# A change to a kernel

A Trainium2 kernel in raw Bass. Each change is traced through the code before it is run; then its result is given, and at the end why.

## The inputs

The reference program's inputs, by name, type and shape:

~~~text
x: float32 [1, 256, 256]
ctx_768: float32 [1, 4096, 192]
mask_1x1xSxS2_bk0: bool [1, 1, 256, 4096]
L0_xattn_ln_gamma: float32 [256]
L0_xattn_ln_beta: float32 [256]
L0_xattn_Wq: float32 [256, 1024]
L0_xattn_Wkv: float32 [192, 2048]
L0_xattn_Wo: float32 [1024, 256]
L0_xattn_bo: float32 [256]
L0_attn_Wqkv_w: float32 [768, 256]
L0_attn_Wqkv_b: float32 [768]
L0_attn_proj: float32 [24, 16]
L0_attn_out_w: float32 [256, 256]
L0_attn_out_b: float32 [256]
L0_ffn_w_q: float32 [2048, 256]
L0_ffn_keys: float32 [8, 64, 2, 128]
L0_ffn_expert_down: float32 [4096, 256]
L0_ffn_expert_up: float32 [4096, 256]
L0_ffn_norm_w: float32 [256]
L1_xattn_Wq: float32 [256, 256]
L1_xattn_bq: float32 [256]
L1_xattn_Wk: float32 [192, 256]
L1_xattn_bk: float32 [256]
L1_xattn_Wv: float32 [192, 256]
L1_xattn_bv: float32 [256]
L1_attn_wq: float32 [256, 256]
L1_attn_bq: float32 [256]
L1_attn_wk: float32 [256, 256]
L1_attn_bk: float32 [256]
L1_attn_wv: float32 [256, 256]
L1_attn_bv: float32 [256]
L1_attn_wo: float32 [256, 256]
L1_attn_bo: float32 [256]
L1_ffn_W_gate_router: float32 [256, 8]
L1_ffn_expert_bias: float32 [8]
L1_ffn_Wg: float32 [8, 256, 192]
L1_ffn_Wu: float32 [8, 256, 192]
L1_ffn_Wd: float32 [8, 192, 256]
L1_ffn_Wg_s: float32 [256, 192]
L1_ffn_Wu_s: float32 [256, 192]
L1_ffn_Wd_s: float32 [192, 256]
~~~

## The kernel

This version passes the check below. Parts that the changes do not touch are left out, as marked.

~~~python
from contextlib import ExitStack
# ... lines 2 to 11 stand in the diff
U8 = mybir.dt.uint8
P = 128
T = 256
TT = T // P
D = 256
DC = D // P
CD = 192
S2 = 4096
BLK = 512
NBLK = S2 // BLK
KT_PER = BLK // P
XH, XD = 16, 64
MASKED = -1e30
LH, LM = 16, 24
EXPERTS = 4096
ET = EXPERTS // P
EH, NK = 8, 64
GS = 16
FF, MOE = 192, 8
FALL = (MOE + 1) * FF
FT = (FALL + P - 1) // P
# ... lines 33 to 35 left out
ROWS = ["L0_xattn_bo", "L0_attn_v_b", "L0_attn_out_b", "L1_attn_bv", "L1_attn_bo"]
class Chain:
    def __init__(self, eng, sem):
        self.eng, self.sem, self.n = eng, sem, 0
    def __call__(self, ins):
        self.n += 1
        ins.then_inc(self.sem, 1)
        self.eng.wait_ge(self.sem, self.n)
def build(nc, a, out):
# ... lines 45 to 55 stand in the diff
        xnT = sb("xnT", [P, DC, T])
# ... lines 57 to 63 left out
        rows = sb("rows", [1, len(ROWS) * D])
# ... lines 65 to 67 left out
        def row(name):
# ... lines 69 to 76 stand in the diff
        o_acc = region_g[:, 0:2048].rearrange("p (t n) -> p t n", t=TT)
        prob = region_g[:, 2048:4096].rearrange("p (b t k) -> p b t k", b=2, t=TT)
        probT = region_g[:, 4096:6144].rearrange("p (b t k) -> p b t k", b=2, t=TT)
        mask_w = region_g[:, 6144:8192]
# ... lines 81 to 88 stand in the diff
        proj = region_u[:, 3072:3200]
        minus_half = region_u[:, 3200:3328]
        band = region_u[:, 3328:3840].rearrange("p (t k) -> p t k", t=TT)
        mixT = region_u[:, 3840:4224]
        def part(region, at, size):
            return region[:, at:at + size]
        q2T = part(region_a, 0, 1024).rearrange("p (c n) -> p c n", c=4)
        k2T = part(region_a, 1024, 1024).rearrange("p (c n) -> p c n", c=4)
# ... lines 97 to 100 left out
        fqT = part(region_a, 6144, 1024).rearrange("p (c n) -> p c n", c=4)
# ... lines 102 to 111 left out
        k2_diag = part(region_a, 8192, 4096).rearrange("p (c g n) -> p c g n", c=4, g=4)
        fq_diag = part(region_a, 0, 4096).rearrange("p (c g n) -> p c g n", c=4, g=4)
# ... lines 114 to 121 stand in the diff
        hidden = region_g[:, :].rearrange("p (h t) -> p h t", h=ET)
        hot_lo = part(region_a, 0, GS * P).bitcast(BF16).rearrange("p (b l s) -> p b l s", b=2, s=GS)
        hot_hi = part(region_a, 2048, 3 * GS * ET).bitcast(BF16).rearrange("p (b w h s) -> p b w h s", b=2, w=3, s=GS)
# ... lines 125 to 128 left out
        iota = part(region_a, 5120, P)
# ... lines 130 to 141 left out
        expert = part(region_a, 3072, P).rearrange("p (t k) -> p t k", t=TT)
# ... lines 143 to 149 stand in the diff
        wv4b = part(qT_flat, 1154, D)[0:CD - P + 1]
        ctxT_a = region_d[:, 0:S2]
        ctxT_b = region_d[0:CD - P + 1, S2:2 * S2]
        ctx_rows = part(region_a, 8192, S2 // P * CD).rearrange("p (k d) -> p k d", k=S2 // P)
# ... lines 154 to 168 left out
        w5 = wo[:, :, :].rearrange("p c n -> p (c n)").rearrange("p (w c n) -> p w c n", w=4, c=DC)
# ... lines 170 to 175 left out
        keep5 = part(region_g, 6016, 512).rearrange("p (t n) -> p t n", t=TT)
        fill5 = part(region_g, 6528, 512).rearrange("p (t n) -> p t n", t=TT)
        wg6 = part(region_u, 0, DC * FALL).rearrange("p (c n) -> p c n", c=DC)
        wu6 = part(region_u, DC * FALL, DC * FALL).rearrange("p (c n) -> p c n", c=DC)
        wd6 = part(region_a, 0, FT * D).rearrange("p (m n) -> p m n", m=FT)
        owner6 = part(region_a, FT * D, FALL)[0:MOE + 1]
        wr6 = part(region_a, FT * D + FALL, DC * MOE).rearrange("p (c n) -> p c n", c=DC)
        ebias6 = part(region_a, FT * D + FALL + 16, MOE)
        iota6 = part(region_a, FT * D + FALL + 24, MOE)
# ... lines 185 to 195 left out
        nm2 = sb("nm2", [P, TT, LH])
# ... lines 197 to 203 stand in the diff
        any_q = sb("any_q", [P, TT])
# ... lines 205 to 209 left out
        nm_blk = sb("nm_blk", [P, XH, TT])
        nm_new = sb("nm_new", [P, XH, TT])
# ... lines 212 to 215 left out
        x_in, weights_in, mask_in, small_in, wkv_in, wo_in = (
            sem(n) for n in ("x_in", "weights_in", "mask_in", "small_in", "wkv_in", "wo_in"))
        ctx_landed, ctx_free = sem("ctx_landed"), sem("ctx_free")
        dve_step, act_step = sem("dve_step"), sem("act_step")
        consts_set = sem("consts_set")
# ... lines 221 to 228 stand in the diff
            sem(n) for n in ("pT_psum", "pT_ready0", "pT_ready1", "o_psum", "o_added"))
        l_scaled, run_kept = sem("l_scaled"), sem("run_kept")
        o_normed, oT_psum, oT_ready, y_psum, x_ready = (
            sem(n) for n in ("o_normed", "oT_psum", "oT_ready", "y_psum", "x_ready"))
        var_ready, rstd_ready = sem("var_ready"), sem("rstd_ready")
        stored = sem("stored")
        late_w_in, ctxT_in, ctx_rows_in, masks5_in, moe_in, moe_small_in = (
            sem(n) for n in ("late_w_in", "ctxT_in", "ctx_rows_in", "masks5_in", "moe_in", "moe_small_in"))
        q4_psum, q4_ready, qk4_psum, qk4_ready = (
            sem(n) for n in ("q4_psum", "q4_ready", "qk4_psum", "qk4_ready"))
# ... lines 239 to 250 left out
        up_in = sem("up_in")
        sim_in, experts_in, wsim_psum, wsim_ready, iota_in = (
            sem(n) for n in ("sim_in", "experts_in", "wsim_psum", "wsim_ready", "iota_in"))
        sim_psum, down_psum, gelu_ready, chosen_ready, chosenT_psum = (
            sem(n) for n in ("sim_psum", "down_psum", "gelu_ready", "chosen_ready", "chosenT_psum"))
# ... lines 256 to 258 left out
        qk2_psum, q2_ready, k2_ready, v2_psum, v2_ready = (
            sem(n) for n in ("qk2_psum", "q2_ready", "k2_ready", "v2_psum", "v2_ready"))
        fq_psum, fk_psum, k_maxed, k_stab_ready, fq_arg, fk_arg, fq_ready, fk_ready = (
            sem(n) for n in ("fq_psum", "fk_psum", "k_maxed", "k_stab_ready", "fq_arg", "fk_arg", "fq_ready", "fk_ready"))
        k2_diag_zero, k2_diag_in, fq_diag_zero, fq_diag_in, pvT_ready, hvT_ready, turned_psum = (
            sem(n) for n in ("k2_diag_zero", "k2_diag_in", "fq_diag_zero", "fq_diag_in", "pvT_ready", "hvT_ready",
                             "turned_psum"))
        s2_psum, s2_ready, p2_ready, p2T_psum, p2T_ready, pv2_psum = (
            sem(n) for n in ("s2_psum", "s2_ready", "p2_ready", "p2T_psum", "p2T_ready", "pv2_psum"))
        fT_psum, fqT_ready, fkT_ready, mix_psum, mix_ready, hv_psum = (
            sem(n) for n in ("fT_psum", "fqT_ready", "fkT_ready", "mix_psum", "mix_ready", "hv_psum"))
# ... lines 270 to 282 left out
        def layer_norm(dve, step, src, dst, after=None):
# ... lines 284 to 325 left out
        def _(sp):
# ... lines 327 to 329 left out
            sp.dma_start(ident[:, :], a["ident"]).then_inc(small_in, 16)
# ... lines 331 to 333 left out
            sp.dma_start(rows[:, :], a["rows"]).then_inc(small_in, 16)
            sp.dma_start(wq, a["Wq"].rearrange("(c p) n -> p c n", p=P)).then_inc(weights_in, 16)
# ... lines 336 to 342 stand in the diff
            for dst, name in ((proj, "proj"), (minus_half, "minus_half"), (mixT, "mixT"), (qk_bias[:, :], "qk_bias")):
                sp.dma_start(dst, a[name]).then_inc(lin_in, 16)
            sp.dma_start(band, a["band"].rearrange("p (t k) -> p t k", t=TT)).then_inc(lin_in, 16)
            sp.wait_ge(range_set, 1)
            first = sp.value_load(rng_i[0:1, 0:1], min_val=0, max_val=NBLK - 1)
# ... lines 348 to 404 stand in the diff
                             start=True, stop=True).then_inc(blocks_counted, 1)
# ... lines 406 to 408 left out
            for m in range(8):
                dst = bank[2 + m // 2][:, (m % 2) * T:(m % 2 + 1) * T]
# ... lines 411 to 416 left out
            for c in range(DC):
                for g in range(2 * EH):
                    if g == 0 and c == 0:
                        pe.wait_ge(range_set, 1)
                    mm = nc.tensor.matmul(bank[(0, 1, 6, 7)[2 * c + g // EH]][:, (g % EH) * NK:(g % EH + 1) * NK],
                                          lhsT=w_q3[:, g, c * P:(c + 1) * P], rhs=keysT[:, g * NK:(g + 1) * NK],
# ... lines 423 to 429 stand in the diff
            pe.wait_ge(q_ready, 4)
# ... lines 431 to 466 stand in the diff
                        pe.wait_ge(prob_ready, 2 * base + (2 * h + t + 1))
# ... lines 468 to 500 left out
            for t in range(TT):
                dst = bank[4][:, t * D:(t + 1) * D]
                nc.tensor.matmul(dst, lhsT=ones[0:1, :], rhs=row("L0_xattn_bo"), start=True, stop=False)
                for c in range(8):
# ... lines 505 to 510 stand in the diff
            for m in range(8):
# ... lines 512 to 517 left out
            for t in range(TT):
                dst = bank[6][:, t * D:(t + 1) * D]
# ... lines 520 to 612 left out
            mixed_values(3)
# ... lines 614 to 619 stand in the diff
                for half in range(2):
                    for c in range(DC):
                        mm = nc.tensor.matmul(bank[2 + 2 * t + half][:, :], lhsT=xnT[:, c, t * P:(t + 1) * P],
# ... lines 623 to 625 left out
            pe.wait_ge(experts_in, 32)
# ... lines 627 to 641 left out
            with pe.Fori(0, P // GS // 2) as i:
                two = pe.snap(i * 2)
                for g in range(2):
                    pe.wait_ge(hot_ready, two + (g + 1))
                    pe.wait_ge(hidden_ready, two + (g + 1))
                    for t in range(TT):
                        own = slice(64 * t, 64 * t + 64)
# ... lines 649 to 654 left out
            pe.wait_ge(gelu_ready, ET // 2)
            pe.wait_ge(hidden_ready, 2 + P // GS)
            pe.wait_ge(up_in, 32)
            for t in range(TT):
                for e in range(ET):
# ... lines 660 to 665 stand in the diff
            for m in range(DC):
                for c in range(DC):
                    mm = nc.tensor.matmul(bank[2][:, m * T:(m + 1) * T], lhsT=wq4[:, c, m * P:(m + 1) * P],
# ... lines 669 to 725 left out
            for t in range(TT):
                nc.tensor.matmul(bank[2][:, t * D:(t + 1) * D], lhsT=o4T_a[:, t * P:(t + 1) * P], rhs=wv4a,
                                 start=True, stop=False)
# ... lines 729 to 734 stand in the diff
                for m in range(DC):
                    for c in range(DC):
                        mm = nc.tensor.matmul(bank[3 + w][:, m * T:(m + 1) * T], lhsT=w5[:, w, c, m * P:(m + 1) * P],
                                              rhs=xnT[:, c, :], start=c == 0, stop=c == DC - 1)
                mm.then_inc(qkv5_psum, 1)
            for t in range(TT):
                dst = bank[5][:, t * D:(t + 1) * D]
# ... lines 742 to 760 left out
            for t in range(TT):
                for j in range(TT):
                    mm = nc.tensor.matmul(bank[1][:, t * D:(t + 1) * D],
                                          lhsT=p5T[:, (2 * t + j) * P:(2 * t + j + 1) * P], rhs=v5[:, j, :],
# ... lines 765 to 770 stand in the diff
            for t in range(TT):
                for c in range(DC):
                    mm = nc.tensor.matmul(bank[2][:, t * MOE:(t + 1) * MOE], lhsT=xnT[:, c, t * P:(t + 1) * P],
                                          rhs=wr6[:, c, :], start=c == 0, stop=c == DC - 1)
            mm.then_inc(router_psum, 1)
            pe.wait_ge(moe_in, 64)
# ... lines 777 to 812 left out
        def _(act):
# ... lines 814 to 817 left out
            nc.scalar.activation(xnT[:, 0, :], bank[1][:, 0:T], ACT.Identity, bias=column("L0_xattn_ln_beta", 0),
                                 scale=column("L0_xattn_ln_gamma", 0)).then_inc(xnT_ready, 1)
            for j in range(4):
# ... lines 821 to 826 stand in the diff
                base = act.snap(i * XH)
# ... lines 828 to 841 stand in the diff
                def copy_pT(h):
# ... lines 843 to 845 left out
                    nc.scalar.copy(probT[:, h % 2, 1, :], bank[5][:, :]).then_inc(pT_ready1, 1)
# ... lines 847 to 851 left out
            for j in range(0, 4, 2):
# ... lines 853 to 858 stand in the diff
            for m in range(4):
                act.wait_ge(qk2_psum, 3 + m // 2)
                ins = nc.scalar.activation(k2T[:, m, :], bank[4 + m // 2][:, (m % 2) * T:(m % 2 + 1) * T], ACT.Identity,
                                           bias=qk_bias[:, 4 + m:5 + m], scale=0.5).then_inc(k2_ready, 1)
            act.wait_ge(k2_ready, 4)
            nc.scalar.activation(k2sq, k2T, ACT.Square).then_inc(k2_ready, 1)
# ... lines 865 to 891 left out
            nc.scalar.copy(pvT[:, 2:4, :], two_chunks(3)).then_inc(pvT_ready, 1)
# ... lines 893 to 897 left out
            nc.scalar.activation(stat[:, 1], stat[:, 0], ACT.Exp, scale=-1.0).then_inc(gap_exp, 1)
            for k in range(2):
                act.wait_ge(hv_psum, 2 * k + 2)
# ... lines 901 to 906 stand in the diff
            nc.scalar.activation(xnT[:, 0, :], bank[0][:, 0:T], ACT.Copy, scale=column("L0_ffn_norm_w", 0)
                                 ).then_inc(xnT_ready, 1)
            for b in range(ET // 2):
                act.wait_ge(down_psum, b + 1)
# ... lines 911 to 916 stand in the diff
            act.wait_ge(qk4_psum, 1)
            nc.scalar.copy(qk_a, bank[3][:, 0:T]).then_inc(qk4_ready, 1)
# ... lines 919 to 929 left out
            def copy_p4T(u):
# ... lines 931 to 933 left out
                nc.scalar.copy(p4T[:, u % 2, 0:512], bank[4][:, :]).then_inc(p4T_ready0, 1)
            for u in range(UNITS + 1):
                if u < UNITS:
                    exps4(u)
                if u >= 1:
# ... lines 939 to 944 stand in the diff
            act.wait_ge(qkv5_psum, 2)
            for m in range(DC):
                nc.scalar.activation(k5T[:, m, :], bank[4][:, m * T:(m + 1) * T], ACT.Identity,
                                     bias=column("L1_attn_bk", m)).then_inc(qkv5_ready, 1)
            for t in range(TT):
                act.wait_ge(s5_ready, t + 1)
                nc.scalar.activation(p5[:, t, :], s5[:, t, :], ACT.Exp, scale=-1.0, bias=nm4_new[:, t:t + 1],
# ... lines 952 to 957 stand in the diff
            act.wait_ge(router_psum, 1)
            nc.scalar.activation(r6[:, 0, :, 0:MOE], bank[2][:, 0:TT * MOE].rearrange("p (t e) -> p t e", t=TT),
                                 ACT.Exp, scale=-1.0).then_inc(router_exp, 1)
# ... lines 961 to 967 left out
        def _(dve):
            step = Chain(dve, dve_step)
            nc.vector.memset(ones[:, :], 1.0).then_inc(consts_set, 1)
            nc.vector.memset(nm_run[:, :, :], -2 * MASKED).then_inc(consts_set, 1)
# ... lines 972 to 978 stand in the diff
# ... lines 979 to 983 left out
            nc.vector.tensor_reduce(any_q[:, :], seen[:, :, :], AX.X, ALU.max).then_inc(blocks_seen, 1)
            dve.wait_ge(xnT_psum, 1)
            nc.vector.tensor_scalar(xnT[:, 1, :], bank[7][:, 0:T], column("L0_xattn_ln_gamma", 1), column("L0_xattn_ln_beta", 1),
                                    ALU.mult, ALU.add).then_inc(xnT_ready, 1)
# ... lines 988 to 997 left out
            step(nc.vector.tensor_reduce(r[5][:, 1:2], r[4], AX.X, ALU.max))
            step(nc.vector.tensor_scalar(r[6][:, 0:1], r[5][:, 0:1], float(NBLK), float(NBLK - 1), ALU.add, ALU.min))
# ... lines 1000 to 1028 stand in the diff
                                            ALU.min).then_inc(nm_ready, 1)
                    dve.wait_ge(nm_ready, base + (h + 1))
                    nc.vector.tensor_tensor(m_diff[:, h, :], nm_new[:, h, :], nm_run[:, h, :],
                                            ALU.subtract).then_inc(diff_ready, 1)
# ... lines 1033 to 1067 left out
            ins.then_inc(o_normed, 1)
# ... lines 1069 to 1072 left out
            dve.wait_ge(y_psum, 1)
# ... lines 1074 to 1079 stand in the diff
            nc.vector.memset(part(region_a, 4096, 2048), 0.0)
# ... lines 1081 to 1084 left out
            for m in range(4):
                dve.wait_ge(qk2_psum, 1 + m // 2)
                nc.vector.tensor_scalar(q2T[:, m, :], bank[2 + m // 2][:, (m % 2) * T:(m % 2 + 1) * T], 0.5,
                                        qk_bias[:, m:m + 1], ALU.mult, ALU.add).then_inc(q2_ready, 1)
# ... lines 1089 to 1166 left out
            dve.wait_ge(y_psum, 2)
# ... lines 1168 to 1173 stand in the diff
                                                     accum_out=mv[:, t, 1:2])
# ... lines 1175 to 1252 left out
            def weigh(g, n, at):
                dve.wait_ge(mixw_psum, n)
                for t in range(TT):
                    own = hidden[:, :, bass.ds(at + t * P, GS)]
# ... lines 1257 to 1270 left out
            dve.wait_ge(y_psum, 3)
# ... lines 1272 to 1277 stand in the diff
            nc.vector.memset(o4T_b[CD - P:CD - P + 1], 1.0).then_inc(ones4_set, 1)
            nc.vector.memset(nm4_run[:, :], 3e38)
# ... lines 1280 to 1334 left out
            nc.vector.tensor_copy(o4T_b[0:CD - P], bank[1][0:CD - P, 0:T]).then_inc(o4T_ready, 1)
            dve.wait_ge(y_psum, 4)
# ... lines 1337 to 1342 stand in the diff
            dve.wait_ge(qkv5_psum, 1)
            for m in range(DC):
                nc.vector.tensor_scalar(q5T[:, m, :], bank[3][:, m * T:(m + 1) * T], column("L1_attn_bq", m),
                                        D ** -0.5, ALU.add, ALU.mult).then_inc(qkv5_ready, 1)
            dve.wait_ge(qkv5_psum, 3)
            nc.vector.tensor_copy(v5, bank[5][:, :].rearrange("p (t n) -> p t n", t=TT)).then_inc(v5_ready, 1)
            dve.wait_ge(masks5_in, 32)
            for t in range(TT):
                dve.wait_ge(s5_psum, t + 1)
                step(nc.vector.tensor_tensor(s5[:, t], bank[6 + t][:, 0:T], keep5[:, t], ALU.mult))
                nc.vector.tensor_tensor_reduce(s5[:, t], s5[:, t], fill5[:, t], -1.0, 3e38, ALU.add, ALU.min,
                                               accum_out=nm4_new[:, t:t + 1]).then_inc(s5_ready, 1)
# ... lines 1355 to 1363 left out
            dve.wait_ge(y_psum, 5)
# ... lines 1365 to 1370 stand in the diff
            dve.wait_ge(xnT_psum, 6)
# ... lines 1372 to 1408 left out
            for t in range(TT):
                ins = nc.vector.tensor_tensor(x_res[:, t], x_res[:, t], bank[(7, 0)[t]][:, 0:D], ALU.add)
# ... lines 1411 to 1416 stand in the diff
            nc.gpsimd.partition_all_reduce(k_stab[:, :], k_max[:, :], P, bass.bass_isa.ReduceOp.max
                                           ).then_inc(k_stab_ready, 1)
            pool.wait_ge(fk_psum, 2)
            nc.gpsimd.memset(part(region_a, 2048, 2048), 0.0).then_inc(fq_diag_zero, 1)
            pool.wait_ge(s2_psum, LH)
            pool.wait_ge(k2_diag_in, 64)
            nc.gpsimd.memset(part(region_a, 0, 2048), 0.0).then_inc(fq_diag_zero, 1)
# ... lines 1424 to 1459 left out
        "keep5": by_tile(key > query + 1), "fill5": by_tile(np.where(key > query + 1, 0, -1e9)),
        "owner6": (np.arange(FALL)[None] // FF == np.arange(MOE + 1)[:, None]).astype(np.float32),
        "iota": np.tile(np.arange(P, dtype=np.float32), (P, 1)),
# ... lines 1463 to 1481 left out
~~~

## The check

Each version is built for the chip and then run in the instruction-level simulator with its race detector on. The run must end, and the outputs must be finite and agree with the reference within bounds. A version can fail by a data race, a semaphore race, a deadlock, NaN or inf, wrong values, a read of memory that it has not written, or a refusal by the build. The simulator fills memory that was never written with NaN and refuses most reads of bytes that still belong to an earlier tile.

## Change 1, to the kernel above

~~~diff
--- before.py
+++ after.py
@@ -2,10 +2,12 @@
 import numpy as np
 import concourse.bass as bass
 from concourse import mybir
+STAGES = 6
 ACT = mybir.ActivationFunctionType
 ALU = mybir.AluOpType
 AX = mybir.AxisListType
 F32 = mybir.dt.float32
+F32R = mybir.dt.float32r
 BF16 = mybir.dt.bfloat16
 U32 = mybir.dt.uint32
 I32 = mybir.dt.int32
@@ -45,11 +47,13 @@
     with ExitStack() as ctx:
         def sb(name, shape, dt=F32):
             return ctx.enter_context(nc.sbuf_tensor(name, shape, dt))
+        def at_end(name, shape, back):
+            return nc.alloc_sbuf_tensor_at(name, shape, F32R, offset=nc.sbuf_base - 4 * back)
         def sem(name):
             return ctx.enter_context(nc.semaphore(name))
         bank = [ctx.enter_context(nc.psum_tensor(f"bank{i}", [P, 512], F32)) for i in range(8)]
         ident = sb("ident", [P, P])
-        ident_h = sb("ident_h", [P, P], BF16)
+        turns = sb("turns", [P, XH])
         ones = sb("ones", [P, P])
         x_res = sb("x_res", [P, TT, D])
         xn = sb("xn", [P, TT, D])
@@ -69,8 +73,13 @@
             k = ROWS.index(name) * D
             return rows[0:1, k:k + D]
         region_a = sb("region_a", [P, 14336])
+        keys_in_a = at_end("keys_in_a", [P, 8 * BLK], 14336)
+        wkv_parts = at_end("wkv_parts", [P, 2048], 14336 - 8192 - 2048)
         region_g = sb("region_g", [P, 8192])
-        kT = region_a[:, 0:4096].rearrange("p (m k) -> p m k", m=8)
+        def keys_of(h):
+            if h < 8:
+                return keys_in_a[:, h * BLK:(h + 1) * BLK]
+            return keys_in_u[:, (h - 8) * BLK:(h - 7) * BLK] if h < XH - 1 else keys_in_qT[:, :]
         v_blk = region_a[:, 4096:8192].rearrange("p (t n) -> p t n", t=KT_PER)
         wkv = region_a[:, 8192:12288].rearrange("p (c n) -> p c n", c=2)
         wq = region_a[:, 12288:14336].rearrange("p (c n) -> p c n", c=2)
@@ -81,8 +90,14 @@
         oT = region_g[:, 2048:4096].rearrange("p (c n) -> p c n", c=8)
         wo = sb("wo", [P, 8, D])
         qT = sb("qT", [P, 8, T])
+        keys_in_qT = at_end("keys_in_qT", [P, BLK], 8 * T)
+        qT_flat = qT[:, :, :].rearrange("p m q -> p (m q)")
         region_u = sb("region_u", [P, 8192])
+        keys_in_u = at_end("keys_in_u", [P, 7 * BLK], 8192 - 4224)
         region_d = sb("region_d", [P, 8192])
+        q_parts = at_end("q_parts", [P, 2, 8, 2, T], 8192)
+        q_upper, q_rest = q_parts[:, 0], q_parts[:, 1]
+        wkv_upper = at_end("wkv_upper", [P, 2048], 8192)[64:128]
         wqk2 = region_u[:, 0:2048].rearrange("p (c n) -> p c n", c=DC)
         wv2 = region_u[:, 2048:2560].rearrange("p (c n) -> p c n", c=DC)
         wo2 = region_u[:, 2560:3072].rearrange("p (c n) -> p c n", c=DC)
@@ -114,8 +129,9 @@
         att = part(region_g, 4160, TT * D).rearrange("p (t h d) -> p t h d", t=TT, h=LH)
         att_flat = part(region_g, 4160, TT * D).rearrange("p (t n) -> p t n", t=TT)
         attT = sb("attT", [P, DC, T])
-        w_q3 = part(region_d, 0, 4096).rearrange("p (g d) -> p g d", g=2 * EH)
-        keysT = part(region_d, 4096, 1024)
+        ctx_b_upper = at_end("ctx_b_upper", [P, BLK], DC * T)
+        w_q3 = part(region_a, 0, 4096).rearrange("p (g d) -> p g d", g=2 * EH)
+        keysT = part(region_u, 4224, 1024)
         downT = region_d[:, :].rearrange("p (c e) -> p c e", c=DC)
         up = region_u[:, :].rearrange("p (h d) -> p h d", h=ET)
         w_sim = sb("w_sim", [P, DC, 2 * EH * NK])
@@ -143,7 +159,6 @@
         expert_i = part(region_a, 3200, P).bitcast(U32).rearrange("p (t k) -> p t k", t=TT)
         split_i = part(region_a, 3328, 2 * P).bitcast(U32).rearrange("p (s t k) -> p s t k", s=2, t=TT)
         chosen = part(region_a, 3584, 3 * P).rearrange("p (s n) -> p s n", s=3)
-        qT_flat = qT[:, :, :].rearrange("p m q -> p (m q)")
         wq4 = part(qT_flat, 0, 512).rearrange("p (c n) -> p c n", c=DC)
         wk4T = part(qT_flat, 512, 2 * (CD + 1)).rearrange("p (c n) -> p c n", c=DC)
         wv4a = part(qT_flat, 898, D)
@@ -197,7 +212,8 @@
         sum2 = sb("sum2", [P, TT, LH])
         stat = sb("stat", [P, 4, TT, LH])
         ctx_a = sb("ctx_a", [P, BLK])
-        ctx_b = sb("ctx_b", [CD - P, BLK])
+        ctx_b = sb("ctx_b", [P, BLK])
+        ctx_b_rest = at_end("ctx_b_rest", [P, BLK], BLK)
         bias_h = sb("bias_h", [P, TT, BLK], BF16)
         seen = sb("seen", [P, TT, NBLK])
         is_row = sb("is_row", [P, TT])
@@ -221,8 +237,11 @@
         blocks_seen, blocks_counted, range_set = sem("blocks_seen"), sem("blocks_counted"), sem("range_set")
         xn_ready, xnT_psum, xnT_ready = sem("xn_ready"), sem("xnT_psum"), sem("xnT_ready")
         q_psum, q_ready = sem("q_psum"), sem("q_ready")
-        bias_ready, k_psum, v_psum, k_ready, v_ready = (
-            sem(n) for n in ("bias_ready", "k_psum", "v_psum", "k_ready", "v_ready"))
+        wkv_split, ctx_split, q_split, q_twice, k_upper_set, k_split, ctx_upper_set = (
+            sem(n) for n in ("wkv_split", "ctx_split", "q_split", "q_twice", "k_upper_set", "k_split",
+                             "ctx_upper_set"))
+        bias_ready, k_psum, v_psum, v_ready = (
+            sem(n) for n in ("bias_ready", "k_psum", "v_psum", "v_ready"))
         s_ready, nm_blk_ready, nm_ready, diff_ready, prob_ready, alpha_ready = (
             sem(n) for n in ("s_ready", "nm_blk_ready", "nm_ready", "diff_ready", "prob_ready", "alpha_ready"))
         pT_psum, pT_ready0, pT_ready1, o_psum, o_added = (
@@ -336,7 +355,8 @@
             sp.dma_start(w_q3, a["w_q"].rearrange("(g p) d -> p g d", p=P)).then_inc(sim_in, 16)
             sp.dma_start(keysT, a["keysT"]).then_inc(sim_in, 16)
             sp.dma_start(wkv[:, 0, :], a["Wkv"][0:P]).then_inc(wkv_in, 16)
-            sp.dma_start(wkv[0:CD - P, 1, :], a["Wkv"][P:CD]).then_inc(wkv_in, 16)
+            for k in range(2):
+                sp.dma_start(wkv[64 * k:64 * k + 64, 1, :], a["Wkv"][P:CD]).then_inc(wkv_in, 16)
             sp.dma_start(wo[:, :, :], a["Wo"].rearrange("(c p) n -> p c n", p=P)).then_inc(wo_in, 16)
             for dst, name in ((wqk2, "wqk2"), (wv2, "wv2"), (wo2, "wo2")):
                 sp.dma_start(dst, a[name].rearrange("(c p) n -> p c n", p=P)).then_inc(lin_in, 16)
@@ -348,57 +368,65 @@
             n_blocks = sp.value_load(rng_i[0:1, 1:2], min_val=1, max_val=NBLK)
             def load_block(b):
                 sp.dma_start(ctx_a[:, :], a["ctxT"][0:P, bass.ds(b * BLK, BLK)]).then_inc(ctx_landed, 16)
-                sp.dma_start(ctx_b[:, :], a["ctxT"][P:CD, bass.ds(b * BLK, BLK)]).then_inc(ctx_landed, 16)
+                for k in range(2):
+                    sp.dma_start(ctx_b[64 * k:64 * k + 64, :], a["ctxT"][P:CD, bass.ds(b * BLK, BLK)]
+                                 ).then_inc(ctx_landed, 16)
             with sp.Fori(0, n_blocks) as i:
                 sp.wait_ge(ctx_free, i + 1)
                 load_block(within(sp, first + i))
-            sp.wait_ge(wsim_psum, 4)
-            for c in range(DC):
-                sp.dma_start(downT[:, c], a["downT"][c * P:(c + 1) * P]).then_inc(experts_in, 16)
-            sp.wait_ge(k2_diag_zero, 1)
-            sp.wait_ge(k2_ready, 4)
-            for g in range(4):
-                own = slice(32 * g, 32 * g + 32)
-                sp.dma_start(k2_diag[own, :, g, :], k2T[own, :, :]).then_inc(k2_diag_in, 16)
-            sp.wait_ge(fq_diag_zero, 2)
-            sp.wait_ge(fqT_ready, 2)
-            for g in range(4):
-                own = slice(32 * g, 32 * g + LM)
-                sp.dma_start(fq_diag[own, :, g, :], fqT[own, :, :]).then_inc(fq_diag_in, 16)
-            sp.wait_ge(x_ready, 2)
-            sp.dma_start(iota, a["iota"]).then_inc(iota_in, 16)
-            for c in range(2):
-                sp.dma_start(up[:, c * 16:(c + 1) * 16], a["up"].rearrange("(h l) d -> l h d", l=P)[:, c * 16:(c + 1) * 16]
-                             ).then_inc(up_in, 16)
-            sp.dma_start(wq4, a["wq4"].rearrange("(c p) n -> p c n", p=P)).then_inc(late_w_in, 16)
-            sp.dma_start(wk4T, a["wk4T"].rearrange("(c p) n -> p c n", p=P)).then_inc(late_w_in, 16)
-            sp.dma_start(wv4a, a["wv4"][0:P]).then_inc(late_w_in, 16)
-            sp.dma_start(wv4b, a["wv4"][P:CD + 1]).then_inc(late_w_in, 16)
-            sp.dma_start(ctx_rows, a["ctx"].rearrange("(k p) d -> p k d", p=P)).then_inc(ctx_rows_in, 16)
-            sp.wait_ge(down_psum, ET // 2)
-            sp.dma_start(ctxT_a, a["ctxT"][0:P]).then_inc(ctxT_in, 16)
-            sp.dma_start(ctxT_b[0:CD - P], a["ctxT"][P:CD]).then_inc(ctxT_in, 16)
-            for w, name in enumerate(("wq5", "wk5", "wv5", "wo5")):
-                sp.dma_start(w5[:, w], a[name].rearrange("(c p) n -> p c n", p=P)).then_inc(late_w_in, 16)
-            sp.wait_ge(x_ready, 3)
-            sp.dma_start(keep5, a["keep5"].rearrange("p (t n) -> p t n", t=TT)).then_inc(masks5_in, 16)
-            sp.dma_start(fill5, a["fill5"].rearrange("p (t n) -> p t n", t=TT)).then_inc(masks5_in, 16)
-            sp.dma_start(wr6, a["wr6"].rearrange("(c p) n -> p c n", p=P)).then_inc(moe_small_in, 16)
-            sp.dma_start(ebias6, a["ebias6"].partition_broadcast(P)).then_inc(moe_small_in, 16)
-            sp.dma_start(iota6, a["iota"][:, 0:MOE]).then_inc(moe_small_in, 16)
-            sp.dma_start(owner6, a["owner6"]).then_inc(moe_small_in, 16)
-            sp.dma_start(wg6, a["wg6"].rearrange("(c p) n -> p c n", p=P)).then_inc(moe_in, 16)
-            sp.dma_start(wu6, a["wu6"].rearrange("(c p) n -> p c n", p=P)).then_inc(moe_in, 16)
-            full = FALL // P
-            sp.dma_start(wd6[:, 0:full], a["wd6"][0:full * P].rearrange("(m p) n -> p m n", p=P)).then_inc(moe_in, 16)
-            sp.dma_start(wd6[0:FALL - full * P, full], a["wd6"][full * P:FALL]).then_inc(moe_in, 16)
-            sp.wait_ge(x_ready, 6)
+            if STAGES >= 3:
+                sp.wait_ge(o_normed, 1)
+                for c in range(DC):
+                    sp.dma_start(downT[:, c], a["downT"][c * P:(c + 1) * P]).then_inc(experts_in, 16)
+            if STAGES >= 2:
+                sp.wait_ge(k2_diag_zero, 1)
+                sp.wait_ge(k2_ready, 4)
+                for g in range(4):
+                    own = slice(32 * g, 32 * g + 32)
+                    sp.dma_start(k2_diag[own, :, g, :], k2T[own, :, :]).then_inc(k2_diag_in, 16)
+                sp.wait_ge(fq_diag_zero, 2)
+                sp.wait_ge(fqT_ready, 2)
+                for g in range(4):
+                    own = slice(32 * g, 32 * g + LM)
+                    sp.dma_start(fq_diag[own, :, g, :], fqT[own, :, :]).then_inc(fq_diag_in, 16)
+            if STAGES >= 3:
+                sp.wait_ge(x_ready, 2)
+                sp.dma_start(iota, a["iota"]).then_inc(iota_in, 16)
+                for c in range(2):
+                    sp.dma_start(up[:, c * 16:(c + 1) * 16], a["up"].rearrange("(h l) d -> l h d", l=P)[:, c * 16:(c + 1) * 16]
+                                 ).then_inc(up_in, 16)
+            if STAGES >= 4:
+                sp.dma_start(wq4, a["wq4"].rearrange("(c p) n -> p c n", p=P)).then_inc(late_w_in, 16)
+                sp.dma_start(wk4T, a["wk4T"].rearrange("(c p) n -> p c n", p=P)).then_inc(late_w_in, 16)
+                sp.dma_start(wv4a, a["wv4"][0:P]).then_inc(late_w_in, 16)
+                sp.dma_start(wv4b, a["wv4"][P:CD + 1]).then_inc(late_w_in, 16)
+                sp.dma_start(ctx_rows, a["ctx"].rearrange("(k p) d -> p k d", p=P)).then_inc(ctx_rows_in, 16)
+                sp.wait_ge(down_psum, ET // 2)
+                sp.dma_start(ctxT_a, a["ctxT"][0:P]).then_inc(ctxT_in, 16)
+                sp.dma_start(ctxT_b[0:CD - P], a["ctxT"][P:CD]).then_inc(ctxT_in, 16)
+            if STAGES >= 5:
+                for w, name in enumerate(("wq5", "wk5", "wv5", "wo5")):
+                    sp.dma_start(w5[:, w], a[name].rearrange("(c p) n -> p c n", p=P)).then_inc(late_w_in, 16)
+                sp.wait_ge(x_ready, 3)
+                sp.dma_start(keep5, a["keep5"].rearrange("p (t n) -> p t n", t=TT)).then_inc(masks5_in, 16)
+                sp.dma_start(fill5, a["fill5"].rearrange("p (t n) -> p t n", t=TT)).then_inc(masks5_in, 16)
+            if STAGES >= 6:
+                sp.dma_start(wr6, a["wr6"].rearrange("(c p) n -> p c n", p=P)).then_inc(moe_small_in, 16)
+                sp.dma_start(ebias6, a["ebias6"].partition_broadcast(P)).then_inc(moe_small_in, 16)
+                sp.dma_start(iota6, a["iota"][:, 0:MOE]).then_inc(moe_small_in, 16)
+                sp.dma_start(owner6, a["owner6"]).then_inc(moe_small_in, 16)
+                sp.dma_start(wg6, a["wg6"].rearrange("(c p) n -> p c n", p=P)).then_inc(moe_in, 16)
+                sp.dma_start(wu6, a["wu6"].rearrange("(c p) n -> p c n", p=P)).then_inc(moe_in, 16)
+                full = FALL // P
+                sp.dma_start(wd6[:, 0:full], a["wd6"][0:full * P].rearrange("(m p) n -> p m n", p=P)).then_inc(moe_in, 16)
+                sp.dma_start(wd6[0:FALL - full * P, full], a["wd6"][full * P:FALL]).then_inc(moe_in, 16)
+            sp.wait_ge(x_ready, STAGES)
             sp.dma_start(out.rearrange("(t p) d -> p t d", p=P), x_res[:, :, :]).then_inc(stored, 16)
             sp.wait_ge(stored, 16)
         @block.tensor
         def _(pe):
             pe.wait_ge(small_in, 80)
-            pe.wait_ge(consts_set, 3)
+            pe.wait_ge(consts_set, 2)
             pe.wait_ge(blocks_seen, 1)
             nc.tensor.matmul(bank[0][0:1, 0:TT * NBLK], lhsT=ones[:, 0:1],
                              rhs=seen[:, :, :].rearrange("p t b -> p (t b)"),
@@ -423,7 +451,8 @@
                                           start=True, stop=True)
                     if g % EH == EH - 1:
                         mm.then_inc(wsim_psum, 1)
-            pe.wait_ge(wkv_in, 32)
+            pe.wait_ge(wkv_in, 48)
+            pe.wait_ge(wkv_split, 2)
             pe.wait_ge(range_set, 1)
             n_blocks = pe.value_load(rng_i[0:1, 1:2], min_val=1, max_val=NBLK)
             pe.wait_ge(wsim_ready, 4)
@@ -431,36 +460,38 @@
             with pe.Fori(0, n_blocks) as i:
                 base = pe.snap(i * XH)
                 base8 = pe.snap(i * 8)
-                pe.wait_ge(ctx_landed, i * 32 + 32)
-                for j in range(16):
-                    if j in (4, 5, 6, 7, 8, 9, 10, 11):
-                        pe.wait_ge(k_ready, base8 + (j - 3))
-                    elif j >= 12:
-                        pe.wait_ge(v_ready, base8 + (j - 11))
-                    for c, rows in ((0, P), (1, CD - P)):
-                        src = (ctx_a, ctx_b)[c]
-                        if j < 8:
-                            lhsT, rhs = wkv[0:rows, c, j * P:(j + 1) * P], src[:, :]
+                pe.wait_ge(ctx_landed, i * 48 + 48)
+                for j in range(8):
+                    for keys in (True, False):
+                        if j >= 2:
+                            pe.wait_ge(k_split if keys else v_ready, base8 + (j - 1))
+                        dst = bank[2 * (j % 2) + (not keys)][:, :]
+                        own = slice(j * P, (j + 1) * P)
+                        tile = slice(j // 2 * P, (j // 2 + 1) * P)
+                        cols = slice(1024 + j % 2 * 512, 1024 + (j % 2 + 1) * 512)
+                        if keys:
+                            nc.tensor.matmul(dst, lhsT=wkv[:, 0, own], rhs=ctx_a[:, :], start=True, stop=False)
                         else:
-                            t, half = (j - 8) // 2, j % 2
-                            lhsT = src[:, t * P:(t + 1) * P]
-                            rhs = wkv[0:rows, c, 1024 + half * 512:1024 + (half + 1) * 512]
-                        mm = nc.tensor.matmul(bank[j % 4][:, :], lhsT=lhsT, rhs=rhs, start=c == 0, stop=c == 1)
-                    mm.then_inc(k_psum if j < 8 else v_psum, 1)
-                pe.wait_ge(bias_ready, i + 1)
-                pe.wait_ge(k_ready, base8 + 8)
+                            nc.tensor.matmul(dst, lhsT=ctx_a[:, tile], rhs=wkv[:, 0, cols], start=True, stop=False)
+                        if j == 0 and keys:
+                            pe.wait_ge(ctx_split, i + 1)
+                        for src in (ctx_b_upper, ctx_b_rest):
+                            lhsT, rhs = (wkv_parts[:, own], src[:, :]) if keys else (src[:, tile], wkv_parts[:, cols])
+                            mm = nc.tensor.matmul(dst, lhsT=lhsT, rhs=rhs, start=False, stop=src is ctx_b_rest)
+                        mm.then_inc(k_psum if keys else v_psum, 1)
+                pe.wait_ge(k_split, base8 + 8)
                 pe.wait_ge(v_ready, base8 + 8)
+                pe.wait_ge(q_twice, 64)
                 def scores(h):
                     if h >= 2:
                         pe.wait_ge(prob_ready, 2 * base + 2 * (h - 1))
                     for t in range(TT):
                         dst = bank[2 * (h % 2) + t][:, :]
-                        rows = slice(XD * (h % 2), XD * (h % 2) + XD)
-                        mm = nc.tensor.matmul(dst, lhsT=qT[rows, h // 2, t * P:(t + 1) * P], rhs=kT[rows, h // 2, :],
-                                              start=True, stop=False)
-                        if h == 0 and t == 0:
-                            mm.then_inc(ctx_free, 1)
-                        mm = nc.tensor.matmul(dst, lhsT=ident_h[:, :], rhs=bias_h[:, t, :], start=False, stop=True)
+                        for q in (q_upper, q_rest):
+                            mm = nc.tensor.matmul(dst, lhsT=q[:, h // 2, h % 2, t * P:(t + 1) * P],
+                                                  rhs=keys_of(h), start=q is q_upper, stop=q is q_rest)
+                            if h == 0 and t == 0 and q is q_upper:
+                                mm.then_inc(ctx_free, 1)
                     mm.then_inc(s_ready, 1)
                 def turn(h):
                     for t in range(TT):
@@ -505,6 +536,8 @@
                     mm = nc.tensor.matmul(dst, lhsT=oT[:, c, t * P:(t + 1) * P], rhs=wo[:, c, :],
                                           start=False, stop=c == 7)
             mm.then_inc(y_psum, 1)
+            if STAGES < 2:
+                return
             turn_xn(pe, 2, (bank[0], bank[1]))
             pe.wait_ge(lin_in, 128)
             pe.wait_ge(xnT_ready, 4)
@@ -614,6 +647,8 @@
             pe.wait_ge(hvT_ready, 2)
             turn_back(hvT, 0)
             turn_and_project(pe, 1, att_flat, (bank[0], bank[1]), wo2, row("L0_attn_out_b"), bank[2])
+            if STAGES < 3:
+                return
             turn_xn(pe, 3, (bank[0], bank[1]))
             pe.wait_ge(xnT_ready, 6)
             for t in range(TT):
@@ -660,6 +695,8 @@
                     mm = nc.tensor.matmul(bank[6][:, t * D:(t + 1) * D], lhsT=hidden[:, e, t * P:(t + 1) * P],
                                           rhs=up[:, e, :], start=e == 0, stop=e == ET - 1)
             mm.then_inc(y_psum, 1)
+            if STAGES < 4:
+                return
             turn_xn(pe, 4, (bank[0], bank[1]))
             pe.wait_ge(late_w_in, 128)
             pe.wait_ge(xnT_ready, 8)
@@ -729,6 +766,8 @@
                 mm = nc.tensor.matmul(bank[2][:, t * D:(t + 1) * D], lhsT=o4T_b[:, t * P:(t + 1) * P], rhs=wv4b,
                                       start=False, stop=True)
             mm.then_inc(y_psum, 1)
+            if STAGES < 5:
+                return
             turn_xn(pe, 5, (bank[0], bank[1]))
             pe.wait_ge(xnT_ready, 10)
             for w in range(2):
@@ -765,6 +804,8 @@
                                           start=j == 0, stop=j == TT - 1)
             mm.then_inc(o5_psum, 1)
             turn_and_project(pe, 2, att_flat, (bank[2], bank[3]), w5[:, 3], row("L1_attn_bo"), bank[4])
+            if STAGES < 6:
+                return
             turn_xn(pe, 6, (bank[0], bank[1]))
             pe.wait_ge(xnT_ready, 12)
             pe.wait_ge(moe_small_in, 64)
@@ -821,6 +862,15 @@
                 act.wait_ge(q_psum, j + 1)
                 nc.scalar.activation(qT[:, 2 * j:2 * j + 2, :], bank[2 + j][:, :].rearrange("p (m q) -> p m q", m=2),
                                      ACT.Copy, scale=XD ** -0.5).then_inc(q_ready, 1)
+            for k in range(4):
+                act.wait_ge(wsim_psum, k + 1)
+                nc.scalar.copy(w_sim[:, k // 2, (k % 2) * 512:(k % 2 + 1) * 512], bank[(0, 1, 6, 7)[k]][:, :]
+                               ).then_inc(wsim_ready, 1)
+            act.wait_ge(q_split, 4)
+            for q in (q_upper, q_rest):
+                for s in range(2):
+                    act.dma_start(q[64 * (1 - s):64 * (1 - s) + 64, :, s, :], q[64 * s:64 * s + 64, :, s, :]
+                                  ).then_inc(q_twice, 16)
             act.wait_ge(range_set, 1)
             n_blocks = act.value_load(rng_i[0:1, 1:2], min_val=1, max_val=NBLK)
             with act.Fori(0, n_blocks) as i:
@@ -828,14 +878,18 @@
                 base8 = act.snap(i * 8)
                 for j in range(8):
                     act.wait_ge(k_psum, base8 + (j + 1))
-                    nc.scalar.copy(kT[:, j, :], bank[j % 4][:, :]).then_inc(k_ready, 1)
+                    nc.scalar.copy(keys_of(2 * j)[0:64], bank[2 * (j % 2)][0:64, :])
+                    nc.scalar.copy(keys_of(2 * j + 1)[64:128], bank[2 * (j % 2)][64:128, :]).then_inc(k_upper_set, 1)
+                    act.wait_ge(v_psum, base8 + (j + 1))
+                    nc.scalar.copy(v_blk[:, j // 2, (j % 2) * 512:(j % 2 + 1) * 512], bank[2 * (j % 2) + 1][:, :]
+                                   ).then_inc(v_ready, 1)
                 def exps(h):
                     act.wait_ge(nm_ready, base + (h + 1))
                     if h >= 2:
                         act.wait_ge(pT_psum, 2 * base + 2 * (h - 1))
                     for t in range(TT):
                         nc.scalar.activation(prob[:, h % 2, t, :], bank[2 * (h % 2) + t][:, :], ACT.Exp,
-                                             bias=nm_new[:, h, t:t + 1],
+                                             scale=-1.0, bias=nm_new[:, h, t:t + 1],
                                              accum_out=l_blk[:, h, t:t + 1]).then_inc(prob_ready, 1)
                     act.wait_ge(diff_ready, base + (h + 1))
                     nc.scalar.activation(alpha[:, h, :], m_diff[:, h, :], ACT.Exp).then_inc(alpha_ready, 1)
@@ -853,6 +907,8 @@
                 act.wait_ge(oT_psum, j + 1)
                 nc.scalar.copy(oT[:, 2 * j:2 * j + 2, :],
                                bank[j][:, :].rearrange("p (m q) -> p m q", m=2)).then_inc(oT_ready, 1)
+            if STAGES < 2:
+                return
             rstd_by_exp(act, 3)
             act.wait_ge(xnT_psum, 2)
             nc.scalar.copy(xnT[:, 0, :], bank[0][:, 0:T]).then_inc(xnT_ready, 1)
@@ -901,6 +957,8 @@
                 nc.scalar.copy(hvT[:, 2 * k:2 * k + 2, :], two_chunks((3, 5)[k])).then_inc(hvT_ready, 1)
             act.wait_ge(attT_psum, 1)
             nc.scalar.copy(attT[:, 0, :], bank[0][:, 0:T]).then_inc(attT_ready, 1)
+            if STAGES < 3:
+                return
             rstd_by_exp(act, 4)
             rstd_by_exp(act, 5)
             act.wait_ge(xnT_psum, 3)
@@ -911,6 +969,8 @@
                 nc.scalar.activation(hidden[:, 2 * b:2 * b + 2, :],
                                      bank[(6, 7, 0, 1)[b % 4]][:, :].rearrange("p (e t) -> p e t", e=2), ACT.Gelu
                                      ).then_inc(gelu_ready, 1)
+            if STAGES < 4:
+                return
             rstd_by_exp(act, 6)
             act.wait_ge(xnT_psum, 4)
             nc.scalar.copy(xnT[:, 0, :], bank[0][:, 0:T]).then_inc(xnT_ready, 1)
@@ -939,6 +999,8 @@
                     copy_p4T(u - 1)
             act.wait_ge(o4T_psum, 1)
             nc.scalar.copy(o4T_a, bank[0][:, 0:T]).then_inc(o4T_ready, 1)
+            if STAGES < 5:
+                return
             rstd_by_exp(act, 7)
             act.wait_ge(xnT_psum, 5)
             nc.scalar.copy(xnT[:, 0, :], bank[0][:, 0:T]).then_inc(xnT_ready, 1)
@@ -952,6 +1014,8 @@
                                      accum_out=l4[:, t:t + 1]).then_inc(p5_ready, 1)
             act.wait_ge(attT_psum, 3)
             nc.scalar.copy(attT[:, 0, :], bank[2][:, 0:T]).then_inc(attT_ready, 1)
+            if STAGES < 6:
+                return
             rstd_by_exp(act, 8)
             act.wait_ge(xnT_psum, 6)
             nc.scalar.copy(xnT[:, 0, :], bank[0][:, 0:T]).then_inc(xnT_ready, 1)
@@ -972,7 +1036,6 @@
             nc.vector.memset(l_run[:, :, :], 0.0).then_inc(ctx_free, 1)
             step(nc.vector.memset(o_acc, 0.0))
             dve.wait_ge(small_in, 80)
-            nc.vector.tensor_copy(ident_h[:, :], ident[:, :]).then_inc(consts_set, 1)
             dve.wait_ge(x_in, 16)
             layer_norm(dve, step, x_res, xn)
             layer_norm(dve, step, xn, xn, after=xn_ready)
@@ -1000,29 +1063,50 @@
             step(nc.vector.tensor_tensor(r[6][:, 1:2], r[5][:, 1:2], r[6][:, 0:1], ALU.subtract))
             step(nc.vector.tensor_scalar(r[6][:, 1:2], r[6][:, 1:2], 1.0, None, ALU.max))
             nc.vector.tensor_copy(rng_i[:, :], r[6][:, 0:2]).then_inc(range_set, 1)
+            dve.wait_ge(wkv_in, 48)
+            step(nc.vector.tensor_copy(wkv_upper, wkv[64:128, 1, :]))
+            nc.vector.tensor_copy(wkv_parts[0:64], wkv[0:64, 1, :]).then_inc(wkv_split, 1)
+            nc.vector.tensor_tensor(wkv_parts[64:128], wkv[64:128, 1, :], wkv_upper.bitcast(F32),
+                                    ALU.subtract).then_inc(wkv_split, 1)
+            dve.wait_ge(q_ready, 4)
+            for s in range(2):
+                own = slice(64 * s, 64 * s + 64)
+                nc.vector.tensor_copy(q_upper[own, :, s, :], qT[own, :, :]).then_inc(q_split, 1)
+            dve.wait_ge(q_split, 2)
+            for s in range(2):
+                own = slice(64 * s, 64 * s + 64)
+                nc.vector.tensor_tensor(q_rest[own, :, s, :], qT[own, :, :], q_upper[own, :, s, :].bitcast(F32),
+                                        ALU.subtract
+                                        ).then_inc(q_split, 1)
             dve.wait_ge(range_set, 1)
             first = dve.value_load(rng_i[0:1, 0:1], min_val=0, max_val=NBLK - 1)
             n_blocks = dve.value_load(rng_i[0:1, 1:2], min_val=1, max_val=NBLK)
-            for k in range(4):
-                dve.wait_ge(wsim_psum, k + 1)
-                nc.vector.tensor_copy(w_sim[:, k // 2, (k % 2) * 512:(k % 2 + 1) * 512], bank[(0, 1, 6, 7)[k]][:, :]
-                                      ).then_inc(wsim_ready, 1)
             mask_b = mask_w.bitcast(U8).rearrange("p (t k) -> p t k", t=TT)
             with dve.Fori(0, n_blocks) as i:
                 base = dve.snap(i * XH)
                 base8 = dve.snap(i * 8)
                 at = within(dve, first + i) * BLK
+                dve.wait_ge(ctx_landed, i * 48 + 48)
+                nc.vector.tensor_copy(ctx_b_upper[:, :], ctx_b[:, :]).then_inc(ctx_upper_set, 1)
+                dve.wait_ge(ctx_upper_set, i + 1)
+                nc.vector.tensor_tensor(ctx_b_rest[:, :], ctx_b[:, :], ctx_b_upper[:, :].bitcast(F32), ALU.subtract
+                                        ).then_inc(ctx_split, 1)
                 nc.vector.tensor_scalar(bias_h[:, :, :], mask_b[:, :, bass.ds(at, BLK)], -1.0, -MASKED,
                                         ALU.add, ALU.mult).then_inc(bias_ready, 1)
+                dve.wait_ge(bias_ready, i + 1)
                 for j in range(8):
-                    dve.wait_ge(v_psum, base8 + (j + 1))
-                    nc.vector.tensor_copy(v_blk[:, j // 2, (j % 2) * 512:(j % 2 + 1) * 512],
-                                          bank[j % 4][:, :]).then_inc(v_ready, 1)
+                    dve.wait_ge(k_upper_set, base8 + (j + 1))
+                    whole, even, odd = bank[2 * (j % 2)], keys_of(2 * j), keys_of(2 * j + 1)
+                    nc.vector.tensor_tensor(even[64:128], whole[0:64, :], even[0:64].bitcast(F32), ALU.subtract)
+                    nc.vector.tensor_tensor(odd[0:64], whole[64:128, :], odd[64:128].bitcast(F32), ALU.subtract
+                                            ).then_inc(k_split, 1)
                 def maxima(h):
                     dve.wait_ge(s_ready, base + (h + 1))
+                    nc.vector.memset(turns[:, h:h + 1], 0.0)
                     for t in range(TT):
-                        ins = nc.vector.tensor_reduce(nm_blk[:, h, t:t + 1], bank[2 * (h % 2) + t][:, :], AX.X,
-                                                      ALU.max, negate=True)
+                        ins = nc.vector.tensor_tensor_reduce(bank[2 * (h % 2) + t][:, :], bank[2 * (h % 2) + t][:, :],
+                                                             bias_h[:, t, :], -1.0, 3e38, ALU.add, ALU.min,
+                                                             accum_out=nm_blk[:, h, t:t + 1])
                     ins.then_inc(nm_blk_ready, 1)
                     dve.wait_ge(nm_blk_ready, base + (h + 1))
                     nc.vector.tensor_tensor(nm_new[:, h, :], nm_blk[:, h, :], nm_run[:, h, :],
@@ -1074,6 +1158,8 @@
             nc.vector.tensor_tensor(x_res[:, :, :], x_res[:, :, :],
                                     bank[4][:, :].rearrange("p (t d) -> p t d", t=TT), ALU.add).then_inc(x_ready, 1)
             dve.wait_ge(x_ready, 1)
+            if STAGES < 2:
+                return
             layer_norm(dve, step, x_res, xn, after=xn_ready)
             nc.vector.memset(v2[:, :, :, 16:17], 1.0)
             nc.vector.memset(v2[:, :, :, 17:32], 0.0)
@@ -1168,6 +1254,8 @@
             nc.vector.tensor_tensor(x_res[:, :, :], x_res[:, :, :],
                                     bank[2][:, :].rearrange("p (t d) -> p t d", t=TT), ALU.add).then_inc(x_ready, 1)
             dve.wait_ge(x_ready, 2)
+            if STAGES < 3:
+                return
             layer_norm(dve, step, x_res, xn)
             for t in range(TT):
                 ins = nc.vector.tensor_tensor_reduce(squares[:, t], xn[:, t], xn[:, t], 1.0, 0.0, ALU.mult, ALU.add,
@@ -1272,6 +1360,8 @@
             nc.vector.tensor_tensor(x_res[:, :, :], x_res[:, :, :],
                                     bank[6][:, :].rearrange("p (t d) -> p t d", t=TT), ALU.add).then_inc(x_ready, 1)
             dve.wait_ge(x_ready, 3)
+            if STAGES < 4:
+                return
             layer_norm(dve, step, x_res, xn, after=xn_ready)
             dve.wait_ge(down_psum, ET // 2)
             nc.vector.memset(ctxT_b[CD - P:CD - P + 1], 1.0).then_inc(ones4_set, 1)
@@ -1337,6 +1427,8 @@
             nc.vector.tensor_tensor(x_res[:, :, :], x_res[:, :, :],
                                     bank[2][:, :].rearrange("p (t d) -> p t d", t=TT), ALU.add).then_inc(x_ready, 1)
             dve.wait_ge(x_ready, 4)
+            if STAGES < 5:
+                return
             layer_norm(dve, step, x_res, xn, after=xn_ready)
             dve.wait_ge(xnT_psum, 5)
             nc.vector.tensor_copy(xnT[:, 1, :], bank[1][:, 0:T]).then_inc(xnT_ready, 1)
@@ -1365,6 +1457,8 @@
             nc.vector.tensor_tensor(x_res[:, :, :], x_res[:, :, :],
                                     bank[4][:, :].rearrange("p (t d) -> p t d", t=TT), ALU.add).then_inc(x_ready, 1)
             dve.wait_ge(x_ready, 5)
+            if STAGES < 6:
+                return
             layer_norm(dve, step, x_res, xn, after=xn_ready)
             nc.vector.memset(r6[:, 5, :, MOE:MOE + 1], 1.0)
             dve.wait_ge(moe_small_in, 64)
@@ -1411,6 +1505,8 @@
             ins.then_inc(x_ready, 1)
         @block.gpsimd
         def _(pool):
+            if STAGES < 2:
+                return
             pool.wait_ge(x_ready, 1)
             nc.gpsimd.memset(part(region_a, 8192, 4096), 0.0).then_inc(k2_diag_zero, 1)
             pool.wait_ge(k_maxed, 1)
~~~

### Trace

1. The diff, in order.
   - Constants and names: `STAGES = 6` and `F32R` are added, and `at_end` makes F32R names over the tail of the last `sb` tensor. `ident_h` goes and `turns` comes.
   - Key storage: `kT` gives way to `keys_of(h)` over region_a, region_u and qT.
   - Other aliases: `wkv_parts` lies on wkv's second half. `q_parts` and `wkv_upper` lie on region_d, `ctx_b_upper` on attT, and `ctx_b_rest` on ctx_b. `w_q3` moves to region_a and `keysT` to region_u.
   - SP: wkv and ctx tails are loaded twice, and the downT load now waits on `o_normed`. The stage guards are added.
   - PE: new K/V loop over banks 0-3, and scores from two F32R products without the bias matmul.
   - ACT: w_sim copies, `q_twice` DMAs, K and V copies, and `scale=-1.0`.
   - DVE: splits, key remainders, and bias inside `tensor_tensor_reduce`.

2. Stage guards. With `STAGES = 6` every `if STAGES < n: return` is false and every SP block is issued. `sp.wait_ge(x_ready, STAGES)` is still 6. Nothing is skipped.

3. Addresses, in fp32 elements.
   - `keys_in_a` has back 14336, so it is region_a 0..4096.
   - `wkv_parts` has back 4096, so it is 10240..12288, exactly `wkv[:, 1, :]`.
   - `keys_in_u` has back 3968, so it starts at 4224 and takes 7*512 = 3584, ending at 7808. That is clear of `mixT`, which ends at 4224.
   - `keys_in_qT` is qT 0..512, `q_parts` is 2*8*2*256 = 8192 (all of region_d), and `ctx_b_upper` is 512 (all of attT).
   - Heads 0-7, 8-14 and 15 cover all 16. `ident_h` took 256 bytes per partition and `turns` takes 64, so space does not grow.

4. Do keys overwrite `w_q3` or `keysT` too soon? ACT's first key write follows `act.wait_ge(k_psum, base8 + (j + 1))`. That increment comes from a PE matmul after all w_sim matmuls, and the Trainium skill's TensorE page says matmuls complete in program order. Closed.

5. Does `keys_of(15)` destroy qT while the split reads it? DVE's `q_rest` subtractions bring `q_split` to 4 and ACT holds at `act.wait_ge(q_split, 4)` before its loop. The scores now read only `q_parts`. Closed.

6. wkv split. Both halves land by `wkv_in` = 48 (three DMAs). `step(...)` waits for `wkv_upper`, then rows 0:64 are rounded in place and rows 64:128 become w minus upper. Both SBUF inputs of the subtraction start at partition 64, so the two-quadrant hang has no instance. `q_upper` later overwrites `wkv_upper` on the same FIFO engine. PE waits `wkv_split` 2. Closed.

7. q split and copy. DVE writes partitions 0:64 for s=0 and 64:128 for s=1. It waits `q_split` 2 before reading upper. The four ACT-issued DMAs fill the opposite halves, giving 64 on `q_twice`, which PE awaits in full. Sources and destinations are disjoint, with no cast. All 128 rows of every lhsT are written.

8. Context handshake. SP's first load needs the initial `ctx_free` increment. Trip 0 lands 48, and PE and DVE both wait 48. For trip 1 both wait 96, and for the last trip n-1 it is 48n. Can trip 1's DMA overwrite ctx_b while in use? `ctx_free` rises at the first score matmul, after PE awaited `ctx_split`, `k_split` and all tail matmuls. DVE rewrites `ctx_b_upper` only after the next landing. Its own read-after-write is closed by `dve.wait_ge(ctx_upper_set, i + 1)`. No early DMA increment can satisfy a pending wait, since both consumers had passed theirs.

9. K/V banks. j=0 uses 0 and 1; j=1 uses 2 and 3. At j=2, PE waits `k_split` and `v_ready` for base8+1, the count after j=0. At j=7 it waits base8+6, after j=5. Trip 0 is preceded by `q_ready` 4 and `wsim_ready` 4. Later trips are preceded by the `prob_ready` waits of every head's turn. Could ACT and DVE meet in a bank? ACT's key copies finish before `k_upper_set` lets DVE read the even bank, and ACT then reads the odd-numbered V bank. The first ACT copy has no increment, but the second on that strict FIFO does. No collision.

10. Key remainders. `even[64:128] = whole[0:64] - even[0:64]` has a PSUM and an SBUF input at partition 0, with output at 64. The odd one mirrors it. Each has one PSUM input, which is legal. With q duplicated, q_upper and q_rest each multiply upper plus rest, so the whole product is formed. The context product likewise pairs weight upper and rest rows with duplicated ctx rows. PE waits `k_split` base8+8 before scores, and old scores precede new `k_psum` increments, so reuse is ordered.

11. Scores and softmax. The reduce form, as used for s5, writes -(s + bias) and takes the minimum into `nm_blk`, which equals the negated maximum. Then `scale=-1.0, bias=nm_new` gives exp(s + bias - max). Masked entries get -1e30 through `bias_h`, and `bias_ready` i+1 closes DVE's own read. The output to PSUM is fp32. ACT reads after `nm_ready`, and PE rewrites a bank for head h after `prob_ready` 2*base+2(h-1), the count after head h-2. Head 2 waits 2 and head 15 waits 28. `turns` is written only and read nowhere printed.

12. Removed waits. `consts_set` drops to 2, matching two memsets. PE no longer needs `bias_ready`, having no bias read. The w_sim copies moved to ACT with four increments. Could this block? ACT needs `wsim_psum` from PE, whose printed waits before those matmuls include `range_set`, given earlier by DVE. `q_split` then needs only `q_ready` from ACT's earlier work. There is no cycle.

13. downT now overwrites `q_parts`. SP waits `o_normed`, which follows the value accumulation of all heads and thus all score matmuls. PE still waits `experts_in` 32. Up and wq4 loads over region_u and qT are later, after `x_ready` 2. attT is next written after the attention of stage 2.

14. Builder side. F32R matmuls read only names allocated as F32R, written by DVE or ACT with F32R outputs or by same-dtype DMA. The Trainium skill does not say how the builder judges overlapping names. The printed accesses name every converted tensor consistently. Precision keeps upper and remainder on both operands, so near-fp32 results are expected.

15. Weighing. No printed line yields a missing wait, wrong count or bad operand. The riskiest new access is overwriting ctx_b and its aliases across trips, closed by `ctx_free` on the first score matmul behind `k_split` and `ctx_split`. The residual risk is in the overlapping F32R allocation. The forecast is that the version passes.

Verdict before the run: it passes the check (chance of passing: 80 in 100).

### Result

The version was refused by the build.

~~~text
ValueError: only gpsimd can initiate dmas that cast (dtypes that differ, or float32r to float32r), but attempted to cast in_=AP(tensor=SBTensorHandle(name='q_parts_53', shape=VecI64([128, 2, 8, 2, 256]), dtype=dt.float32r, base_partition=0, manual_sbuf_range=(168416, 201184), manual_base_name='q_parts', donated_from=None), offset=0, ap=[[8192, 64], [512, 8], [1, 256]], const_val=None, runtime_checks=(), dep_tracking_offset=None) to out=AP(tensor=SBTensorHandle(name='q_parts_53', shape=VecI64([128, 2, 8, 2, 256]), dtype=dt.float32r, base_partition=0, manual_sbuf_range=(168416, 201184), manual_base_name='q_parts', donated_from=None), offset=524288, ap=[[8192, 64], [512, 8], [1, 256]], const_val=None, runtime_checks=(), dep_tracking_offset=None)
  line 1575, in kernel: build(nc, aps, out)
  line 853, in build: @block.scalar
  line 872, in _: act.dma_start(q[64 * (1 - s):64 * (1 - s) + 64, :, s, :], q[64 * s:64 * s + 64, :, s, :]
~~~

## Trying a fix

The message says that only gpsimd may start a casting DMA, and counts float32r to float32r as a cast. `at_end` allocates `q_parts` as `F32R`, so both sides of ACT's `act.dma_start(q[64 * (1 - s):64 * (1 - s) + 64, :, s, :], ...)` are float32r. The first pass, `q_upper` with s=0, is refused: source offset 0, destination offset 524288 = 64*8192, which is partition 64. The change introduced this line; `q_rest` and s=1 would fail alike. No other printed DMA names an `F32R` tensor. This repair fills the opposite halves from a queue allowed to cast, after all four splits. Moving the loop to Pool keeps the declared float32r output for PE, which an F32 view of the destination might lose. ACT keeps its `q_split` wait ahead of head 15's keys, which overwrite qT.

~~~diff
--- before.py
+++ after.py
@@ -868,8 +868,4 @@
                                ).then_inc(wsim_ready, 1)
             act.wait_ge(q_split, 4)
-            for q in (q_upper, q_rest):
-                for s in range(2):
-                    act.dma_start(q[64 * (1 - s):64 * (1 - s) + 64, :, s, :], q[64 * s:64 * s + 64, :, s, :]
-                                  ).then_inc(q_twice, 16)
             act.wait_ge(range_set, 1)
             n_blocks = act.value_load(rng_i[0:1, 1:2], min_val=1, max_val=NBLK)
@@ -1506,4 +1502,9 @@
         @block.gpsimd
         def _(pool):
+            pool.wait_ge(q_split, 4)
+            for q in (q_upper, q_rest):
+                for s in range(2):
+                    pool.dma_start(q[64 * (1 - s):64 * (1 - s) + 64, :, s, :], q[64 * s:64 * s + 64, :, s, :]
+                                   ).then_inc(q_twice, 16)
             if STAGES < 2:
                 return
~~~

Pool is the issuer that the message allows. It waits for `q_split` 4 and posts 4*16 = 64, the count PE awaits before the scores. Pool's older work starts only at `x_ready` 1, so no cycle arises. A second rounding of float32r values should leave them unchanged. The remaining risk is a later build or race complaint about the overlapping float32r names, which the first refusal hid; passing is still more likely than not. Chance of passing: 72 in 100.

The patched version failed with a data race.

~~~text
RaceCondition: Single-core race (core 0)
WRITE(q_parts_53) without proper synchronization with prior op READ(wkv_upper_54) which is DVE instruction #44, but this WRITE is only synchronized with DVE instructions through #42.
Prior Instruction I-2825 : DVE TensorTensor out=[dt.float32r@wkv_parts_50_set+131072:[[2048, 64], [1, 2048]]] in=[dt.float32@region_a_set+927744:[[14336, 64], [1, 2048]], dt.float32@wkv_upper_54_set+131072:[[2048, 64], [1, 2048]]] op=AluOpType.subtract  update:S[wkv_split]++1
Current Instruction I-2828 : DVE TensorCopy out=[dt.float32r@q_parts_53_set+524544:[[8192, 64], [512, 8], [1, 256]]] in=[dt.float32@qT_set+131072:[[2048, 64], [1, 2048]]]  update:S[q_split]++1
~~~

### A second try, on top of the first

The build now accepts the kernel, so the first cause was right and its patch stands; a race that the refusal hid now shows. `at_end` puts `q_parts` and `wkv_upper` both at the start of region_d. DVE instruction #44, the subtraction into `wkv_parts[64:128]`, reads `wkv_upper`. The current write, `q_upper[own, :, s, :]` with s=1, starts at partition 64 over those bytes. DVE has waited only through #42, the `step(...)` copy; `q_ready` 4 comes from ACT and proves nothing of #44. Step 6 trusted FIFO order, which does not prove that #44 finished reading. #44 raises `wkv_split` to 2, so a DVE wait for 2 before the copies supplies the order. The other printed rewrites of aliased names sit behind waits on their readers.

~~~diff
--- before.py
+++ after.py
@@ -1065,4 +1065,5 @@
             nc.vector.tensor_tensor(wkv_parts[64:128], wkv[64:128, 1, :], wkv_upper.bitcast(F32),
                                     ALU.subtract).then_inc(wkv_split, 1)
+            dve.wait_ge(wkv_split, 2)
             dve.wait_ge(q_ready, 4)
             for s in range(2):
~~~

Both `wkv_split` increments come from DVE instructions issued before the new wait, so it cannot block, and nothing raises the count further. It orders both `q_upper` copies after #44; the `q_rest` writes lie beyond `wkv_upper` and follow anyway. The loop's DVE read-after-write pairs have waits, and reuse across trips passes through PE. What remains is an unseen fault in a left-out part, or values off the reference, neither of which the runs have reached. Chance of passing: 77 in 100.

The patched version passed the check.

The passing run confirms both patches together: Pool may issue the float32r DMAs, and a DVE wait for `wkv_split` 2 ends the reported race. The first patch cures the refusal. The patched version was not run on a chip. The `q_upper` copy with s=0 writes partitions 0:64 and misses `wkv_upper`, so the wait could stand before s=1 alone; as placed it holds that copy too. The halves are still filled by DMA, from Pool's queue instead of ACT's.

## Why change 1 failed

The DMA page of the Trainium skill gives the rule behind the message: a float32r source is read as float32, so a float32r destination always casts, and a cast during DMA is for GpSimd only. Float32r on both sides is therefore no defence.

The passing kernel had no `F32R` names. Its on-chip DMAs, such as `k2_diag[own, :, g, :]` from `k2T`, are F32 on both sides.

The second fault has its own rule: in this check the order of issue on one engine does not prove that an earlier compute instruction's read has ended. For compute instructions of one engine, a later write to the same bytes needs a wait that covers the reader, or an explicit drain, also where the two go by different names. Before the change neither `wkv_upper` nor `q_parts` existed.

On a chip. The build refuses this version, so no program exists and nothing reaches a chip.

The trace in hindsight. Step 7 went wrong: "Sources and destinations are disjoint, with no cast." The four DMAs are disjoint, but each writes a float32r destination, which counts as a cast. Step 14 let them pass again with "or by same-dtype DMA", and looked for risk in overlapping names instead.

Step 6 also closed too much. It saw that `q_upper` overwrites `wkv_upper` and accepted "on the same FIFO engine" as the order. The check asked for a wait, and the printed lines had none between the two that covers the reader. Both faults could be read from the printed code.

The address sums in step 3, the waits in steps 8 and 9 (base8+1 at j=2, base8+6 at j=7) and the head counts in step 11 recount correctly, and the patched version passed with those lines as they were. Step 15's finding of no missing wait and no bad operand falls with steps 6 and 7.

To carry over. When a change retypes a buffer as float32r, check the issuing engine of every DMA that writes it. A float32r destination counts as a cast even from a float32r source, and only GpSimd may issue it. Where two names share bytes, look for a wait between the last read of one and the first write of the other, even on one engine.
